# Final image's back stage: both layer norms move to VectorE, and its transposes, projection and gate matmuls get separate PSUM banks

A Trainium2 kernel in raw Bass, reviewed for correctness before it was run.

## The reference

~~~python
import numpy as np
import jax
import jax.numpy as jnp
def _softmax(x, axis=-1):
    return jax.nn.softmax(x, axis=axis)
def _gelu(x):
    return jax.nn.gelu(x, approximate=True)
def _silu(x):
    return jax.nn.silu(x)
def _sigmoid(x):
    return jax.nn.sigmoid(x)
def _layernorm(x, axis=-1, eps=1e-05):
    m = jnp.mean(x, axis=axis, keepdims=True)
    v = jnp.var(x, axis=axis, keepdims=True)
    return (x - m) / jnp.sqrt(v + eps)
def _scatter_add(tgt, idx, src, axis=0):
    return tgt.at[idx].add(src)
def _segment_sum(src, seg, n):
    return jax.ops.segment_sum(src, seg, n)
kernel_name = 'mk_metaformer_d1_conv_nhwc256_r4_3808c6'
def setup_inputs(seed: int=0):
    np.random.seed(seed)
    _w = jnp.asarray
    def _rec_inputs():
        import jax
        import jax.numpy as jnp
        _gk = jax.random.key(seed)
        x = -0.0003929 + 0.9999 * jax.random.normal(jax.random.fold_in(_gk, 1), (4, 32, 32, 64), jnp.float32)
        return x
    x = _rec_inputs()
    def _L0_conv_setup():
        import jax, jax.numpy as jnp
        import numpy as np
        from jax import lax
        def layer_norm(x, g, b, eps=1e-05):
            mu = jnp.mean(x, axis=-1, keepdims=True)
            var = jnp.var(x, axis=-1, keepdims=True)
            return (x - mu) / jnp.sqrt(var + eps) * g + b
        def selective_scan(u, delta, A, Bm, Cm, D):
            Bsz, L, d_inner = u.shape
            N = A.shape[1]
            def step(h, inp):
                u_t, d_t, B_t, C_t = inp
                dA = jnp.exp(d_t[..., None] * A)
                h = dA * h + (d_t * u_t)[..., None] * B_t[:, None, :]
                y = jnp.einsum('bdn,bn->bd', h, C_t)
                return (h, y)
            h0 = jnp.zeros((Bsz, d_inner, N), dtype=u.dtype)
            xs = (u.transpose(1, 0, 2), delta.transpose(1, 0, 2), Bm.transpose(1, 0, 2), Cm.transpose(1, 0, 2))
            _, ys = lax.scan(step, h0, xs)
            return ys.transpose(1, 0, 2) + u * D
        def mamba_block(x, in_proj_w, conv_w, conv_b, x_proj_w, dt_proj_w, dt_proj_b, A_log, D, out_proj_w):
            d_inner = in_proj_w.shape[0] // 2
            d_state = A_log.shape[1]
            dt_rank = dt_proj_w.shape[1]
            d_conv = conv_w.shape[-1]
            xz = x @ in_proj_w.T
            xi, z = jnp.split(xz, 2, axis=-1)
            xt = xi.transpose(0, 2, 1)
            kernel = conv_w[:, None, :]
            xc = lax.conv_general_dilated(xt, kernel, (1,), [(d_conv - 1, 0)], feature_group_count=d_inner, dimension_numbers=('NCH', 'OIH', 'NCH'))
            xc = xc + conv_b[None, :, None]
            xs = jax.nn.silu(xc).transpose(0, 2, 1)
            x_dbl = xs @ x_proj_w.T
            dt, Bm, Cm = jnp.split(x_dbl, [dt_rank, dt_rank + d_state], axis=-1)
            delta = jax.nn.softplus(dt @ dt_proj_w.T + dt_proj_b)
            A = -jnp.exp(A_log)
            y = selective_scan(xs, delta, A, Bm, Cm, D)
            y = y * jax.nn.silu(z)
            return y @ out_proj_w.T
        key = jax.random.key(seed)
        ks = jax.random.split(key, 12)
        B, H, W, C = (4, 32, 32, 64)
        d_state, d_conv, expand = (16, 4, 2)
        d_inner = expand * C
        dt_rank = int(np.ceil(C / 16))
        s = 0.02
        A = jnp.tile(jnp.arange(1, d_state + 1, dtype=jnp.float32)[None, :], (d_inner, 1))
        dt0 = jax.random.uniform(ks[9], (d_inner,), minval=0.001, maxval=0.1)
        return {'x': jax.random.normal(ks[0], (B, H, W, C), jnp.float32), 'ln_g': jnp.ones((C,), jnp.float32), 'ln_b': jnp.zeros((C,), jnp.float32), 'in_proj_w': jax.random.normal(ks[1], (2 * d_inner, C), jnp.float32) * s, 'conv_w': jax.random.normal(ks[2], (d_inner, d_conv), jnp.float32) * s, 'conv_b': jnp.zeros((d_inner,), jnp.float32), 'x_proj_w': jax.random.normal(ks[3], (dt_rank + 2 * d_state, d_inner), jnp.float32) * s, 'dt_proj_w': jax.random.normal(ks[4], (d_inner, dt_rank), jnp.float32) * dt_rank ** (-0.5), 'dt_proj_b': jnp.log(jnp.expm1(dt0)), 'A_log': jnp.log(A), 'D': jnp.ones((d_inner,), jnp.float32), 'out_proj_w': jax.random.normal(ks[5], (C, d_inner), jnp.float32) * s, 'proj_w': jax.random.normal(ks[6], (C, C), jnp.float32) * s, 'proj_b': jnp.zeros((C,), jnp.float32), 'skip_scale': jnp.ones((1,), jnp.float32)}
    _L0_conv_all = _L0_conv_setup()
    _L0_conv_in = {k: v for k, v in _L0_conv_all.items() if k in ('ln_g', 'ln_b', 'in_proj_w', 'conv_w', 'conv_b', 'x_proj_w', 'dt_proj_w', 'dt_proj_b', 'A_log', 'D', 'out_proj_w', 'proj_w', 'proj_b', 'skip_scale')}
    del _L0_conv_all
    def _L0_ffn_setup():
        import math
        import jax, jax.numpy as jnp
        import numpy as np
        CAPACITY_FACTOR = 1.25
        key = jax.random.key(seed)
        ks = jax.random.split(key, 5)
        B, L, D, F, E = (8, 2048, 64, 256, 8)
        h = jax.random.normal(ks[0], (B, L, D), dtype=jnp.float32)
        gate_w = jax.random.normal(ks[1], (D, E), dtype=jnp.float32) * 0.02
        gate_b = jnp.zeros((E,), dtype=jnp.float32)
        w1 = jax.random.normal(ks[2], (E, D, F), dtype=jnp.float32) * (1.0 / math.sqrt(D))
        b1 = jnp.zeros((E, F), dtype=jnp.float32)
        w2 = jax.random.normal(ks[3], (E, F, D), dtype=jnp.float32) * (1.0 / math.sqrt(F))
        b2 = jnp.zeros((E, D), dtype=jnp.float32)
        return {'h': h, 'gate_w': gate_w, 'gate_b': gate_b, 'w1': w1, 'b1': b1, 'w2': w2, 'b2': b2}
    _L0_ffn_all = _L0_ffn_setup()
    _L0_ffn_in = {k: v for k, v in _L0_ffn_all.items() if k in ('gate_w', 'gate_b', 'w1', 'b1', 'w2', 'b2')}
    del _L0_ffn_all
    return {'x': x, 'L0_conv_ln_g': _L0_conv_in['ln_g'], 'L0_conv_ln_b': _L0_conv_in['ln_b'], 'L0_conv_in_proj_w': _L0_conv_in['in_proj_w'], 'L0_conv_conv_w': _L0_conv_in['conv_w'], 'L0_conv_conv_b': _L0_conv_in['conv_b'], 'L0_conv_x_proj_w': _L0_conv_in['x_proj_w'], 'L0_conv_dt_proj_w': _L0_conv_in['dt_proj_w'], 'L0_conv_dt_proj_b': _L0_conv_in['dt_proj_b'], 'L0_conv_A_log': _L0_conv_in['A_log'], 'L0_conv_D': _L0_conv_in['D'], 'L0_conv_out_proj_w': _L0_conv_in['out_proj_w'], 'L0_conv_proj_w': _L0_conv_in['proj_w'], 'L0_conv_proj_b': _L0_conv_in['proj_b'], 'L0_conv_skip_scale': _L0_conv_in['skip_scale'], 'L0_ffn_gate_w': _L0_ffn_in['gate_w'], 'L0_ffn_gate_b': _L0_ffn_in['gate_b'], 'L0_ffn_w1': _L0_ffn_in['w1'], 'L0_ffn_b1': _L0_ffn_in['b1'], 'L0_ffn_w2': _L0_ffn_in['w2'], 'L0_ffn_b2': _L0_ffn_in['b2']}
def reference(x, L0_conv_ln_g, L0_conv_ln_b, L0_conv_in_proj_w, L0_conv_conv_w, L0_conv_conv_b, L0_conv_x_proj_w, L0_conv_dt_proj_w, L0_conv_dt_proj_b, L0_conv_A_log, L0_conv_D, L0_conv_out_proj_w, L0_conv_proj_w, L0_conv_proj_b, L0_conv_skip_scale, L0_ffn_gate_w, L0_ffn_gate_b, L0_ffn_w1, L0_ffn_b1, L0_ffn_w2, L0_ffn_b2):
    import jax
    import jax.numpy as jnp
    def _L0_conv_ref(x, ln_g, ln_b, in_proj_w, conv_w, conv_b, x_proj_w, dt_proj_w, dt_proj_b, A_log, D, out_proj_w, proj_w, proj_b, skip_scale):
        import jax, jax.numpy as jnp
        import numpy as np
        from jax import lax
        def layer_norm(x, g, b, eps=1e-05):
            mu = jnp.mean(x, axis=-1, keepdims=True)
            var = jnp.var(x, axis=-1, keepdims=True)
            return (x - mu) / jnp.sqrt(var + eps) * g + b
        def selective_scan(u, delta, A, Bm, Cm, D):
            Bsz, L, d_inner = u.shape
            N = A.shape[1]
            def step(h, inp):
                u_t, d_t, B_t, C_t = inp
                dA = jnp.exp(d_t[..., None] * A)
                h = dA * h + (d_t * u_t)[..., None] * B_t[:, None, :]
                y = jnp.einsum('bdn,bn->bd', h, C_t)
                return (h, y)
            h0 = jnp.zeros((Bsz, d_inner, N), dtype=u.dtype)
            xs = (u.transpose(1, 0, 2), delta.transpose(1, 0, 2), Bm.transpose(1, 0, 2), Cm.transpose(1, 0, 2))
            _, ys = lax.scan(step, h0, xs)
            return ys.transpose(1, 0, 2) + u * D
        def mamba_block(x, in_proj_w, conv_w, conv_b, x_proj_w, dt_proj_w, dt_proj_b, A_log, D, out_proj_w):
            d_inner = in_proj_w.shape[0] // 2
            d_state = A_log.shape[1]
            dt_rank = dt_proj_w.shape[1]
            d_conv = conv_w.shape[-1]
            xz = x @ in_proj_w.T
            xi, z = jnp.split(xz, 2, axis=-1)
            xt = xi.transpose(0, 2, 1)
            kernel = conv_w[:, None, :]
            xc = lax.conv_general_dilated(xt, kernel, (1,), [(d_conv - 1, 0)], feature_group_count=d_inner, dimension_numbers=('NCH', 'OIH', 'NCH'))
            xc = xc + conv_b[None, :, None]
            xs = jax.nn.silu(xc).transpose(0, 2, 1)
            x_dbl = xs @ x_proj_w.T
            dt, Bm, Cm = jnp.split(x_dbl, [dt_rank, dt_rank + d_state], axis=-1)
            delta = jax.nn.softplus(dt @ dt_proj_w.T + dt_proj_b)
            A = -jnp.exp(A_log)
            y = selective_scan(xs, delta, A, Bm, Cm, D)
            y = y * jax.nn.silu(z)
            return y @ out_proj_w.T
        B, H, W, C = x.shape
        xc = x.transpose(0, 3, 1, 2)
        L = H * W
        x_flat = xc.reshape(B, C, L).transpose(0, 2, 1)
        x_norm = layer_norm(x_flat, ln_g, ln_b)
        y = mamba_block(x_norm, in_proj_w, conv_w, conv_b, x_proj_w, dt_proj_w, dt_proj_b, A_log, D, out_proj_w)
        y = y + skip_scale * x_norm
        y = layer_norm(y, ln_g, ln_b)
        y = y @ proj_w.T + proj_b
        out = y.transpose(0, 2, 1).reshape(B, -1, H, W)
        return out.transpose(0, 2, 3, 1)
    def _L0_ffn_ref(h, gate_w, gate_b, w1, b1, w2, b2):
        import math
        import jax, jax.numpy as jnp
        import numpy as np
        CAPACITY_FACTOR = 1.25
        B, L, D = h.shape
        E = gate_w.shape[1]
        T = B * L
        C = max(1, math.ceil(CAPACITY_FACTOR * T / E))
        x = h.reshape(T, D)
        logits = x @ gate_w + gate_b
        probs = jax.nn.softmax(logits, axis=-1)
        idx = jnp.argmax(probs, axis=-1)
        prb = jnp.take_along_axis(probs, idx[:, None], axis=1)[:, 0]
        one_hot = jax.nn.one_hot(idx, E, dtype=jnp.float32)
        pos = (jnp.cumsum(one_hot, axis=0) * one_hot).sum(-1).astype(jnp.int32) - 1
        kept = pos < C
        pos_safe = jnp.where(kept, pos, C)
        buf = jnp.zeros((E, C, D), dtype=h.dtype).at[idx, pos_safe].set(x, mode='drop')
        hmid = jax.nn.relu(jnp.einsum('ecd,edf->ecf', buf, w1) + b1[:, None, :])
        ybuf = jnp.einsum('ecf,efd->ecd', hmid, w2) + b2[:, None, :]
        pos_g = jnp.minimum(pos, C - 1)
        y_tok = ybuf[idx, pos_g] * (prb * kept)[:, None]
        y = y_tok.reshape(B, L, D)
        y = jnp.nan_to_num(y, nan=0.0, posinf=10000.0, neginf=-10000.0)
        return y
    def _gn(v, G=32, eps=1e-05):
        B_, H_, W_, C_ = v.shape
        g = v.reshape(B_, H_, W_, G, C_ // G)
        m = jnp.mean(g, axis=(1, 2, 4), keepdims=True)
        s = jnp.var(g, axis=(1, 2, 4), keepdims=True)
        return ((g - m) / jnp.sqrt(s + eps)).reshape(v.shape)
    def _ln_c(v, eps=1e-06):
        m = jnp.mean(v, axis=-1, keepdims=True)
        s = jnp.var(v, axis=-1, keepdims=True)
        return (v - m) / jnp.sqrt(s + eps)
    def _ln_t(v, eps=1e-05):
        m = jnp.mean(v, axis=-1, keepdims=True)
        s = jnp.var(v, axis=-1, keepdims=True)
        return (v - m) / jnp.sqrt(s + eps)
    def _to_tokens(v):
        B_, H_, W_, C_ = v.shape
        return v.reshape(B_, H_ * W_, C_)
    def _from_tokens(t, like):
        return t.reshape(like.shape)
    x = x + _L0_conv_ref(_ln_c(x), L0_conv_ln_g, L0_conv_ln_b, L0_conv_in_proj_w, L0_conv_conv_w, L0_conv_conv_b, L0_conv_x_proj_w, L0_conv_dt_proj_w, L0_conv_dt_proj_b, L0_conv_A_log, L0_conv_D, L0_conv_out_proj_w, L0_conv_proj_w, L0_conv_proj_b, L0_conv_skip_scale)
    t = _to_tokens(x)
    t = t + _L0_ffn_ref(_ln_t(t), L0_ffn_gate_w, L0_ffn_gate_b, L0_ffn_w1, L0_ffn_b1, L0_ffn_w2, L0_ffn_b2)
    x = _from_tokens(t, x)
    return x
_drawn_inputs = setup_inputs
def setup_inputs(seed=0):
    import zlib
    import numpy as np
    out = dict(_drawn_inputs(seed))
    spreads = {'L0_conv_ln_g': (1.0, 0.2),
     'L0_conv_ln_b': (0.0, 0.1),
     'L0_conv_conv_b': (0.0, 0.8),
     'L0_conv_D': (1.0, 0.6),
     'L0_conv_proj_b': (0.0, 0.1),
     'L0_ffn_gate_b': (0.0, 0.1),
     'L0_ffn_b1': (0.0, 0.8),
     'L0_ffn_b2': (0.0, 0.694)}
    factors = {'L0_conv_in_proj_w': 8.0,
     'L0_conv_conv_w': 8.0,
     'L0_conv_x_proj_w': 8.0,
     'L0_conv_dt_proj_w': 8.0,
     'L0_conv_dt_proj_b': 8.0,
     'L0_conv_A_log': 8.0,
     'L0_conv_out_proj_w': 8.0}
    for name, (base, spread) in spreads.items():
        noise = np.random.default_rng([zlib.crc32(name.encode()), seed]).standard_normal(out[name].shape)
        drawn = base * np.exp(spread * noise) if base else spread * noise
        out[name] = jnp.asarray(drawn.astype(out[name].dtype))
    for name, factor in factors.items():
        out[name] = (out[name] * factor).astype(out[name].dtype)
    return out
~~~

## The kernel before

This version passed the check below.

Parts that the change does not touch are left out, as marked.

~~~python
from contextlib import ExitStack
import concourse.bass as bass
from concourse import mybir
ALU = mybir.AluOpType
ACT = mybir.ActivationFunctionType
AX = mybir.AxisListType.X
F32 = mybir.dt.float32
BF16 = mybir.dt.bfloat16
I32 = mybir.dt.int32
P = 128
B, H, W, C = 4, 32, 32, 64
L = H * W
T = L // P
DI = 2 * C
N = 16
R = 4
TAPS = 4
HALF = 512
E, F = 8, 256
CAP = (B * L * 5 // 4 + E - 1) // E
ET = CAP // P
LN_C_EPS, LN_EPS = 1e-6, 1e-5
R_ONE, R_RES, R_PRB, R_ID, ROW = C, C + 1, 2 * C + 1, 2 * C + 2, 2 * C + 3
NOWHERE = 1 << 20
SENT = 16 * T
class Chain:
    def __init__(self, eng, sem, turn, steps):
        self.eng, self.sem, self.base, self.steps, self.n = eng, sem, turn * steps, steps, 0
    def __call__(self, ins):
# ... lines 30 to 32 left out
        self.eng.wait_ge(self.sem, self.base + self.n)
    def end(self):
        assert self.n == self.steps, (self.n, self.steps)
def metaformer_layer(nc, x, ln_g, ln_b, in_proj_w, conv_w, conv_b, x_proj_w, dt_proj_w, dt_proj_b, A_log,
# ... lines 37 to 40 left out
    slots_dram = nc.dram_tensor("slots", (E * CAP, ROW), F32, kind="Internal").ap()
    with ExitStack() as ctx:
        def sb(name, shape, dt=F32):
            return ctx.enter_context(nc.sbuf_tensor(name, shape, dt))
        def sem(name):
            return ctx.enter_context(nc.semaphore(name))
        Bp = ctx.enter_context(nc.psum_tensor("Bp", [P, L], F32))
        Cp = ctx.enter_context(nc.psum_tensor("Cp", [P, L], F32))
        Yp = ctx.enter_context(nc.psum_tensor("Yp", [P, L], F32))
        M0 = ctx.enter_context(nc.psum_tensor("M0", [P, HALF], F32))
        M1 = ctx.enter_context(nc.psum_tensor("M1", [P, HALF], F32))
# ... lines 52 to 100 left out
        PW = sb("PW", [C + 1, C])
# ... lines 102 to 159 left out
        h1 = within(prod, 4 * CAP, 2, CAP)
        ye = within(dA, 0, 4, ET, C)
        yo = within(dA, 4 * ET * C, 2, ET, C)
        fin = within(dA, 2 * L, ET, C).bitcast(I32)
        x_first, x_rest = sem("x_first"), sem("x_rest")
        w_first, w_in, late_in = sem("w_first"), sem("w_in"), sem("late_in")
        pool_const, pool_init = sem("pool_const"), sem("pool_init")
        sel_done, taps_done = sem("sel_done"), sem("taps_done")
        conv_tr, conv_ev, w_fold, w_tr, w_ev, w_mm, w_ready, aneg_done, a_exp = map(
            sem, "conv_tr conv_ev w_fold w_tr w_ev w_mm w_ready aneg_done a_exp".split())
        n_sum, n_mean, n_xm, n_sq, n_var, n_rstd, n_z = map(sem, "n_sum n_mean n_xm n_sq n_var n_rstd n_z".split())
        (f_z, f_tr, f_top, f_mx, f_xcr, f_mz, f_zr, f_silu, f_gate, f_skx, f_bc, f_hi, f_rest, f_mid, f_lo, f_btr,
         f_parts, f_dt, f_am, f_abs, f_exp, f_one, f_ln, f_sq, f_less, f_high, f_pick, f_delta, f_du) = map(sem, (
             "f_z f_tr f_top f_mx f_xcr f_mz f_zr f_silu f_gate f_skx f_bc f_hi f_rest f_mid f_lo f_btr "
             "f_parts f_dt f_am f_abs f_exp f_one f_ln f_sq f_less f_high f_pick f_delta f_du").split())
        s_B, s_mul, s_dA, s_scan, s_C, s_ccp, s_pD, s_pP, s_sum = map(sem, (
            "s_B s_mul s_dA s_scan s_C s_ccp s_pD s_pP s_sum").split())
        (b_yt, b_yg, b_op, b_y2, b_sum, b_xm, b_sq, b_var, b_n2, b_tr, b_n2T, b_pr, b_t1, b_sum3, b_sq3,
         b_var3, b_h3, b_tr3, b_h3T, b_gate, b_ld, b_ex, b_oh, b_pos, b_idx, b_pool, b_dve, b_dve2, b_dve3, b_res, b_sent) = map(sem, (
             "b_yt b_yg b_op b_y2 b_sum b_xm b_sq b_var b_n2 b_tr b_n2T b_pr b_t1 b_sum3 b_sq3 "
             "b_var3 b_h3 b_tr3 b_h3T b_gate b_ld b_ex b_oh b_pos b_idx b_pool b_dve b_dve2 b_dve3 b_res b_sent").split())
        fill_done = sem("fill_done")
        e_in = [sem(f"e_in{e}") for e in range(E)]
        e_out = [sem(f"e_out{i}") for i in range(2)]
        e_zero, e_tr, e_xT, e_up, e_h0, e_h1, e_dn, e_y, e_yo, e_dve, e_diff = map(sem, (
            "e_zero e_tr e_xT e_up e_h0 e_h1 e_dn e_y e_yo e_dve e_diff").split())
        def at(buf, b):
            return buf[:, bass.ds(b, 1), :].rearrange("p b l -> p (b l)")
        def at_half(buf, b, q):
            return buf[:, bass.ds(b, 1), q * HALF:(q + 1) * HALF].rearrange("p b l -> p (b l)")
        def at_tiles(buf, b):
            return buf[:, bass.ds(b, 1), :, :].rearrange("p b t c -> p (b t) c")
        def over(col, n):
            return col.unsqueeze(2).broadcast_to([P, col.shape[1], n])
        def first(b):
            return isinstance(b, int) and b == 0
        def tiles(psum, n, k=T):
            return psum.rearrange("p (t c) -> p t c", t=k)[:, :, 0:n]
        HB = [slice(0, HALF), slice(HALF, L)]
        def bank(f, stage, q):
            if stage == "rows" or stage == "norm":
                return {"norm": (M0, M1), "rows": (M1,)}[stage][q][:, :]
            if not first(f):
                return (M1 if (stage, q) == ("conv", 0) else M0)[:, :]
            return {"conv": Yp, "gate": Cp, "step": Yp}[stage][:, HB[q]]
        def rows_psum(f):
            return bank(f, "rows", 0)[:, 0:T * 2 * N].rearrange("p (t r) -> p t r", t=T)
        block = ctx.enter_context(nc.Block())
        M0b = M0[:, :].bitcast(BF16)
        @block.sync
        def _(sp):
            sp.dma_start(xs_in[:, 0], x_dram[0]).then_inc(x_first, 16)
            for dst, src in ((wi[:, :, :], in_proj_w.rearrange("(h p) c -> p h c", p=P)), (cw[:, :], conv_w),
                             (gcol[:, :], ln_g.unsqueeze(1)), (bcol[:, :], ln_b.unsqueeze(1)),
                             (cb[:, :], conv_b.unsqueeze(1))):
                sp.dma_start(dst, src).then_inc(w_first, 16)
            for dst, src in ((dtb[:, :], dt_proj_b.unsqueeze(1)),
                             (xbc[:, :], x_proj_w[R:R + 2 * N, :]), (xdt[:, :], x_proj_w[0:R, :]),
# ... lines 218 to 222 left out
                             (b1r[:, :], b1.rearrange("e (h f) -> (e h) f", h=2))):
                sp.dma_start(dst, src).then_inc(w_in, 16)
            sp.dma_start(xs_in[:, 1:B], x_dram[1:B].rearrange("b p t c -> p b t c")).then_inc(x_rest, 16)
            for dst, src in ((gw[0:C, :], gate_w), (gw[C:C + 1, :], gate_b.unsqueeze(0)),
                             (w1s[0:C, :, :], w1.rearrange("e c f -> c e f")),
                             (w2s[:, :, :, :], w2.rearrange("e (h f) c -> f e h c", h=2)),
                             (b2s[:, :, :], b2.unsqueeze(0).broadcast_to([P, E, C]))):
                sp.dma_start(dst, src).then_inc(late_in, 16)
            sp.wait_ge(b_sent, 16 + SENT * B)
            for e in range(E):
                sp.dma_start(xe[e], slots_dram[e * CAP:(e + 1) * CAP, :].rearrange("(k p) r -> p k r", p=P)
                             ).then_inc(e_in[e], 16)
        @block.gpsimd
        def _(pool):
# ... lines 237 to 256 left out
            po.iota(ids[:, :, :], pattern=[[L, B], [P, T]], base=0, channel_multiplier=1).then_inc(pool_init, 1)
            pool.wait_ge(pool_init, 4)
            pool.wait_ge(fill_done, 1)
            po.affine_select(out=ident[:, :], in_=ident[:, :], compare_op=ALU.not_equal, fill=1.0, base=0,
                             pattern=[[-1, P]], channel_multiplier=1)
# ... lines 262 to 267 left out
            for k in range(3):
                po.affine_select(out=sel1[:, :], in_=sel1[:, :], compare_op=ALU.not_equal, fill=1.0, base=-32 * k,
                                 pattern=[[-1, 2 * N]], channel_multiplier=1).then_inc(pool_const, 1)
                pool.wait_ge(pool_const, k + 1)
            po.tensor_copy(revc[:, :, :], revi[:, :, :]).then_inc(pool_const, 1)
            pool.wait_ge(pool_const, 4)
            pool.wait_ge(fill_done, 2)
            po.dma_start(slots_dram.rearrange("(k p) r -> p k r", p=P),
                         fill[:, :].unsqueeze(1).broadcast_to([P, E * ET, ROW])).then_inc(b_sent, 16)
            def rstd(link, s, var_sum, o):
                link(po.tensor_tensor(s[:, o, :], s[:, var_sum, :], invC[:, 0:T], ALU.mult))
                link(po.tensor_tensor(s[:, o + 1, :], s[:, o, :], eps5[:, :], ALU.add))
                link(po.tensor_tensor(s[:, o + 2, :], s[:, o + 1, :], mhalf[:, 0:T], ALU.pow))
            def input_norm(k, b0, b1):
                c, m = slice(b0 * T, b1 * T), (b1 - b0) * T
                z, xin = (buf[:, b0:b1].rearrange("p b t c -> p (b t) c") for buf in (fz, xs_in))
                pool.wait_ge(n_sum, k + 1)
                po.tensor_tensor(fs[:, 1, c], fs[:, 0, c], invC[:, 0:m], ALU.mult).then_inc(n_mean, 1)
                pool.wait_ge(n_mean, k + 1)
                po.tensor_tensor(z, xin, over(fs[:, 1, c], C), ALU.subtract).then_inc(n_xm, 1)
                pool.wait_ge(n_var, k + 1)
                link = Chain(pool, n_rstd, k, 3)
                link(po.tensor_tensor(fs[:, 3, c], fs[:, 2, c], in_scale[:, 0:m], ALU.mult))
                link(po.tensor_tensor(fs[:, 4, c], fs[:, 3, c], in_eps[:, 0:m], ALU.add))
                link(po.tensor_tensor(fs[:, 5, c], fs[:, 4, c], mhalf[:, 0:m], ALU.pow))
                link.end()
                po.tensor_tensor(z, z, over(fs[:, 5, c], C), ALU.mult).then_inc(n_z, 1)
            def scan(s, n):
                j = n // 2
                pool.wait_ge(s_ccp, 8 * s + j + 1)
                pool.wait_ge(s_scan, 16 * s + n + 1)
                if not (first(s) and j < 2):
                    pool.wait_ge(s_sum, 16 * s + n - 3)
                po.tensor_tensor(prod[:, 2 + j % 2, :], h[:, 1 + j % 2, :], csb[:, j % 2, :],
                                 ALU.mult).then_inc(s_pP, 1)
            def front(f, n):
                if n == 2:
                    if first(f):
                        pool.wait_ge(f_z, 1)
                        pool.wait_ge(w_fold, 1)
                    po.tensor_tensor(at_tiles(fz, f), at_tiles(fz, f), gskip[:, :].unsqueeze(1).broadcast_to([P, T, C]),
                                     ALU.mult)
                    pool.drain()
                    po.tensor_tensor(at_tiles(skx, f), at_tiles(fz, f), bskip[:, :].unsqueeze(1).broadcast_to([P, T, C]),
                                     ALU.add).then_inc(f_skx, 1)
                if n == 13:
                    pool.wait_ge(f_ln, f + 1)
                    po.tensor_tensor(tabs[:, :], yt_free[:, :], tabs[:, :], ALU.subtract).then_inc(f_less, 1)
                    po.tensor_tensor(trel[:, :], trel[:, :], at(du, f), ALU.add).then_inc(f_high, 1)
            def back(g, n):
                if n in (3, 8):
                    k = 0 if n == 3 else 1
                    pool.wait_ge((b_sum, b_sum3)[k], g + 1)
                    o = 10 * k
                    link = Chain(pool, b_pool, 2 * g + k, 4)
                    link(po.tensor_tensor(bs[:, o + 1, :], bs[:, o, :], invC[:, 0:T], ALU.mult))
                    src = (y2[:, :, :], rows[:, :, R_RES:R_RES + C])[k]
                    po.tensor_tensor(bxm[:, :, :], src, over(bs[:, o + 1, :], C), ALU.subtract).then_inc(b_xm, 1)
                    pool.wait_ge(b_xm, 2 * g + k + 1)
                    po.tensor_tensor((n2, rows)[k][:, :, 0:C], bxm[:, :, :], bxm[:, :, :],
                                     ALU.mult).then_inc((b_sq, b_sq3)[k], 1)
                    links[k] = link
                if n in (4, 9):
                    k = 0 if n == 4 else 1
                    o = 10 * k
                    pool.wait_ge((b_var, b_var3)[k], g + 1)
                    link = links[k]
                    rstd(link, bs, o + 2, o + 3)
                    link.end()
                    dst = (n2[:, :, 0:C], rows[:, :, 0:C])[k]
                    po.tensor_tensor(dst, bxm[:, :, :], over(bs[:, o + 5, :], C),
                                     ALU.mult).then_inc((b_n2, b_h3)[k], 1)
                if n == 16:
                    pool.wait_ge(b_idx, g + 1)
                    po.tensor_tensor(slot[:, :], chosen[:, :], zero[:, :], ALU.add)
                    pool.drain()
                    for t in range(T):
                        po.indirect_dma_start(slots_dram[:, :], bass.IndirectOffsetOnAxis(ap=slot[:, t:t + 1], axis=0),
                                              rows[:, t, :], None, bounds_check=last_slot,
                                              oob_is_err=False).then_inc(b_sent, 16)
                    po.dma_start(out_dram[bass.ds(g, 1)].rearrange("b p t c -> p (b t) c"),
                                 rows[:, :, R_RES:R_RES + C]).then_inc(b_res, 16)
            links = [None, None]
            last_slot = po.to_reg(E * CAP - 1)
# ... lines 352 to 368 left out
            for n in range(17):
                back(B - 1, n)
            pool.wait_ge(b_res, 16 * B)
            for e in range(E):
                pool.wait_ge(e_yo, e + 1)
                for k in range(ET):
                    po.indirect_dma_start(out_rows, bass.IndirectOffsetOnAxis(
                        ap=xe[e][:, k, R_ID:R_ID + 1].bitcast(I32), axis=0), yo[:, e % 2, k, :], None,
                        bounds_check=B * L - 1, oob_is_err=False).then_inc(e_out[e % 2], 16)
            for i in range(2):
                pool.wait_ge(e_out[i], 16 * ET * len(range(i, E, 2)))
        @block.scalar
        def _(act):
# ... lines 382 to 384 left out
            def front(f, n):
# ... lines 386 to 410 left out
                else:
# ... lines 412 to 415 left out
                    if n in (5, 6):
                        q = n - 5
                        act.wait_ge(f_mz, 2 * f + q + 1)
                        ac.activation(at_half(sz, f, q), M0[:, :], ACT.Copy).then_inc(f_zr, 1)
                    if n == 7:
                        act.drain()
# ... lines 422 to 425 left out
                if n == 9 and not first(f) or n == 11.5:
                    act.wait_ge(f_bc, f + 1)
                    ac.activation(bc[:, :, 0, :], rows_psum(f), ACT.Copy).then_inc(f_hi, 1)
                if first(f) and n in (10, 11):
                    act.wait_ge(f_dt, n - 9)
# ... lines 431 to 439 left out
                if not first(f) and n in (10, 11):
                    q = n - 10
                    act.wait_ge(f_dt, 2 * f + q + 1)
                    ac.activation(tabs[:, HB[q]], bank(f, "step", q), ACT.Abs, bias=dtb[:, :])
                    ac.activation(trel[:, HB[q]], bank(f, "step", q), ACT.Relu, bias=dtb[:, :]).then_inc(f_am, 1)
                if not first(f) and n == 11:
                    act.drain()
# ... lines 447 to 449 left out
                if not first(f) and n == 12:
                    act.drain()
                    ac.activation(tabs[:, :], yt_free[:, :], ACT.Ln)
                    ac.activation(yt_free[:, :], yt_free[:, :], ACT.Copy, bias=-1.0).then_inc(f_ln, 1)
                    ac.activation(te[:, :], at(du, f), ACT.Square, scale=0.5 ** 0.5).then_inc(f_sq, 1)
                if n == 13:
                    act.wait_ge(f_btr, f + 1)
                    ac.activation(at(parts, f), M0b[0:96, :], ACT.Copy).then_inc(f_parts, 1)
            def decay(s, n):
                if n >= 3:
                    act.wait_ge(s_scan, 16 * s + n - 2)
                elif not first(s):
                    act.wait_ge(s_scan, 16 * s - (15 - n) % 3)
                ac.activation(dA[:, n % 3, :], delta[:, :], ACT.Exp, scale=aneg[:, n:n + 1]).then_inc(s_dA, 1)
            def scan(s, n):
                if n + 2 < 16:
                    decay(s, n + 2)
                if n % 2:
                    j = n // 2
                    act.wait_ge(s_C, 16 * s + n + 1)
                    if not (first(s) and j < 2):
                        act.wait_ge(s_pP, 8 * s + j - 1)
                    ac.activation(csb[:, j % 2, :], Cp[:, :], ACT.Copy).then_inc(s_ccp, 1)
            def back(g, n):
                if n in (5, 6, 10, 11):
                    k, q = n // 10, (n - 5) % 5
                    act.wait_ge((b_tr, b_tr3)[k], 2 * g + q + 1)
                    ac.activation(bT[:, HB[q]], M1[0:C + 1, :], ACT.Copy).then_inc((b_n2T, b_h3T)[k], 1)
                if n == 14:
                    act.wait_ge(b_ld, g + 1)
                    ac.activation(lex[:, :, :], ld[:, :, :], ACT.Exp).then_inc(b_ex, 1)
            ac.preload_act_table(ACT.Silu)
            def input_norm(k, b0, b1):
                act.wait_ge(n_xm, k + 1)
                ac.activation(squares[:, b0 * T:b1 * T, :], fz[:, b0:b1].rearrange("p b t c -> p (b t) c"),
                              ACT.Square).then_inc(n_sq, 1)
            input_norm(0, 0, 1)
            for n in range(8):
                front(0, n)
            act.wait_ge(w_in, 16 * 13)
            ac.activation(aneg[:, :], alog[:, :], ACT.Exp).then_inc(a_exp, 1)
            input_norm(1, 1, B)
            for n in (10, 11, 11.5, 12, 13):
                front(0, n)
            act.wait_ge(aneg_done, 1)
            def step(s, has_front, has_back):
# ... lines 496 to 512 left out
            def channels(e):
                act.wait_ge(e_tr, e + 1)
                if e >= 2:
                    act.wait_ge(e_up, 2 * (e - 1))
                ac.activation(xT[0:C, e % 2, :], Bp[0:C, 0:CAP], ACT.Copy).then_inc(e_xT, 1)
            channels(0)
            for e in range(E):
                act.wait_ge(e_up, 2 * e + 1)
                if e >= 2:
                    act.wait_ge(e_dn, e - 1)
                ac.activation(h0[:, e % 2, :], Cp[:, 0:CAP], ACT.Relu, bias=b1c[:, 2 * e:2 * e + 1]).then_inc(e_h0, 1)
                act.wait_ge(e_up, 2 * e + 2)
                ac.activation(h1[:, e % 2, :], Yp[:, 0:CAP], ACT.Relu,
# ... lines 526 to 529 left out
        def _(pe):
            te_ = nc.tensor
            idn = ident[:, :]
            def conv_weights():
# ... lines 534 to 537 left out
                te_.transpose(Cp[:, 0:128], taps[:, 0:2, :].rearrange("p k c -> p (k c)"), idn)
                te_.transpose(Cp[:, 128:256], taps[:, 2:4, :].rearrange("p k c -> p (k c)"), idn).then_inc(conv_tr, 1)
            def other_weights():
                te_.transpose(Bp[:, 384:416], xbc[:, :], ident[0:2 * N, 0:2 * N])
                te_.transpose(Bp[0:R, 512:640], dtw[:, :], idn)
                te_.transpose(Bp[:, 640:704], wo[:, :], ident[0:C, 0:C])
                te_.transpose(Bp[0:C, 704:768], pw[:, :], ident[0:C, 0:C])
                te_.transpose(Bp[:, 768:784], b1r[:, :], ident[0:2 * E, 0:2 * E]).then_inc(w_tr, 1)
            def weight_products():
                pe.wait_ge(w_ev, 1)
                te_.matmul(Bp[:, 0:P], xdt[:, :], dtwT[:, :], start=True, stop=True)
                te_.matmul(Bp[0:C + 1, 784:784 + C], gfold[:, :], pwT[:, :], start=True, stop=False)
                te_.matmul(Bp[0:C + 1, 784:784 + C], last1[:, :], pb[:, :], start=False, stop=True).then_inc(w_mm, 1)
                pe.wait_ge(w_ready, 1)
            def front(f, n):
# ... lines 553 to 578 left out
                if n in (9, 10):
# ... lines 580 to 582 left out
                    else:
                        if q == 0:
                            pe.wait_ge(f_zr, 2 * f)
                        else:
                            pe.wait_ge(f_am, 2 * f - 1)
                    te_.matmul(bank(f, "step", q), wdt[:, :], at_half(u, f, q), start=True, stop=True).then_inc(f_dt, 1)
                if n == 8:
                    pe.wait_ge(f_silu, f + 1)
                    if not (isinstance(f, int) and f <= 1):
                        pe.wait_ge(b_t1, f - 1)
                    for t in range(T):
                        ins = te_.matmul(bank(f, "rows", 0)[:, t * 2 * N:(t + 1) * 2 * N], yt_free[:, t * P:(t + 1) * P], bcT[:, :],
                                         start=True, stop=True)
                    ins.then_inc(f_bc, 1)
                if n == 12:
# ... lines 598 to 603 left out
                    ins.then_inc(f_btr, 1)
            def spread(dst, row, s, done):
                for q in range(2):
                    ins = te_.matmul(dst[:, HB[q]], sel[:, row, :], at_half(parts, s, q), start=True, stop=True)
                ins.then_inc(done, 1)
            def add_state(s, n):
                j = n // 2
# ... lines 611 to 621 left out
                if n + 2 < 16:
                    spread_B(s, n + 2)
                if n + 1 < 16:
                    pe.wait_ge((s_pD, s_ccp)[n % 2], 8 * s + n // 2 + 1)
                    spread(Cp, N + n + 1, s, s_C)
            def back(g, n):
                if n == 1:
                    pe.wait_ge(b_yg, g + 1)
                    for t in range(T):
                        ins = te_.matmul(M0[:, t * C:(t + 1) * C], yt[:, t * P:(t + 1) * P], woT[:, :], start=True,
                                         stop=True)
                    ins.then_inc(b_op, 1)
                if n in (4, 5, 10, 11):
                    k, q = n // 10, (n - 4) % 6
                    if q == 0:
                        pe.wait_ge((b_n2, b_h3)[k], g + 1)
                        pe.wait_ge((b_y2, b_t1)[k], g + 1)
                    else:
                        pe.wait_ge((b_n2T, b_h3T)[k], 2 * g + 1)
                    src = (n2, rows)[k]
                    for t in range(4):
                        ins = te_.transpose(M1[0:C + 1, t * P:(t + 1) * P], src[:, 4 * q + t, 0:C + 1], idn)
                    ins.then_inc((b_tr, b_tr3)[k], 1)
                if n == 6:
                    pe.wait_ge(b_n2T, 2 * g + 2)
                    for t in range(T):
                        ins = te_.matmul(M1[:, t * C:(t + 1) * C], bT[:, t * P:(t + 1) * P], PW[:, :], start=True,
                                         stop=True)
                    ins.then_inc(b_pr, 1)
                if n == 12:
                    pe.wait_ge(late_in, 16 * 5)
                    pe.wait_ge(b_h3T, 2 * g + 2)
                    for t in range(T):
                        ins = te_.matmul(M1[:, t * E:(t + 1) * E], bT[:, t * P:(t + 1) * P], gw[:, :], start=True,
                                         stop=True)
                    ins.then_inc(b_gate, 1)
                if n == 14:
                    pe.wait_ge(b_oh, g + 1)
                    te_.matmul(M1[:, T * E:2 * T * E], tri[:, :], oh[:, :, 1:T + 1], start=True, stop=False,
                               skip_group_check=True)
                    te_.matmul(M1[:, T * E:2 * T * E], ones[:, :], before[:, :, 0:T], start=False, stop=True,
                               skip_group_check=True).then_inc(b_pos, 1)
            conv_weights()
            for n in range(7):
                front(0, n)
            pe.wait_ge(w_fold, 1)
            other_weights()
            weight_products()
            for n in (9, 10, 8, 12):
                front(0, n)
            pe.wait_ge(sel_done, 1)
            sums = [[], [0], []] + [[n - 2] for n in range(3, 12)] + [[], [10], [11], [12]]
# ... lines 674 to 709 left out
            for n in range(17):
                back(B - 1, n)
            def turn(e):
                pe.wait_ge(e_in[e], 16)
                if e:
# ... lines 715 to 750 left out
        def _(dve):
            ve = nc.vector
            X = mybir.AxisListType.X
# ... lines 754 to 757 left out
            def input_squares(k, c):
                dve.wait_ge(n_sq, k + 1)
                ve.reduce_sum(fs[:, 2, c], squares[:, c, :], X).then_inc(n_var, 1)
            def normed_tiles(f):
                dve.wait_ge(n_z, 1 if first(f) else 2)
                ve.tensor_copy(zt[:, :, 0:C], at_tiles(fz, f)).then_inc(f_z, 1)
            def front(f, n):
                if n == 9:
                    dve.wait_ge(f_hi, f + 1)
                    ve.tensor_tensor(rest[:, :, :], rows_psum(f), bc[:, :, 0, :], ALU.subtract).then_inc(f_rest, 1)
                    dve.wait_ge(f_rest, f + 1)
                    ve.tensor_copy(bc[:, :, 1, :], rest[:, :, :]).then_inc(f_mid, 1)
                    dve.wait_ge(f_mid, f + 1)
                    ve.tensor_tensor(bc[:, :, 2, :], rest[:, :, :], bc[:, :, 1, :], ALU.subtract).then_inc(f_lo, 1)
                if n == 14:
                    if first(f):
                        dve.wait_ge(f_ln, 1)
                        ve.tensor_tensor(tabs[:, :], bx[:, 1, :], tabs[:, :], ALU.subtract).then_inc(f_less, 1)
                    dve.wait_ge(f_less, f + 1)
                    dve.wait_ge(f_sq, f + 1)
# ... lines 778 to 780 left out
                if n == 15:
                    dve.wait_ge(f_pick, f + 1)
                    dve.wait_ge(f_high, f + 1)
                    if not first(f):
                        dve.wait_ge(s_dA, 16 * f)
                    ve.tensor_tensor(delta[:, :], trel[:, :], tabs[:, :], ALU.subtract).then_inc(f_delta, 1)
                    dve.wait_ge(f_delta, f + 1)
                    ve.tensor_tensor(at(du, f), delta[:, :], at(u, f), ALU.mult).then_inc(f_du, 1)
            def drive(s, n):
                dve.wait_ge(s_B, 16 * s + n + 1)
                ve.tensor_tensor(bx[:, n % 2, :], Bp[:, :], at(du, s), ALU.mult).then_inc(s_mul, 1)
            def scan(s, n):
                j, own = n // 2, n % 2 == 0
                hb = h[:, 0 if own else 1 + j % 2, :]
                if not own and not (first(s) and j < 2):
                    dve.wait_ge(s_pP, 8 * s + j - 1)
                dve.wait_ge(s_mul, 16 * s + n + 1)
                dve.wait_ge(s_dA, 16 * s + n + 1)
                ve.tensor_tensor_scan(hb, dA[:, n % 3, :], bx[:, n % 2, :], 0.0, ALU.mult, ALU.add).then_inc(s_scan, 1)
                if n + 1 < 16:
                    drive(s, n + 1)
                if own:
                    dve.wait_ge(s_scan, 16 * s + n + 1)
                    dve.wait_ge(s_C, 16 * s + n + 1)
                    if not (first(s) and j < 2):
                        dve.wait_ge(s_sum, 16 * s + n - 3)
                    ve.tensor_tensor(prod[:, j % 2, :], Cp[:, :], hb, ALU.mult).then_inc(s_pD, 1)
            def back(g, n):
                if n == 0:
                    dve.wait_ge(s_sum, 16 * g + 16)
                    ve.scalar_tensor_tensor(yt[:, :], at(u, g), Dcol[:, :], Yp[:, :], ALU.mult,
                                            ALU.add).then_inc(b_yt, 1)
                    dve.wait_ge(b_yt, g + 1)
                    dve.wait_ge(f_gate, g + 1)
                    ve.tensor_tensor(yt[:, :], yt[:, :], at(sz, g), ALU.mult).then_inc(b_yg, 1)
                if n == 2:
                    dve.wait_ge(b_op, g + 1)
                    dve.wait_ge(f_skx, g + 1)
                    ve.tensor_tensor(y2[:, :, :], tiles(M0[:, :], C), at_tiles(skx, g), ALU.add).then_inc(b_y2, 1)
                    dve.wait_ge(b_y2, g + 1)
                    ve.reduce_sum(bs[:, 0, :], y2[:, :, :], X).then_inc(b_sum, 1)
                if n in (3, 8):
                    k = n // 8
                    dve.wait_ge((b_sq, b_sq3)[k], g + 1)
                    ve.reduce_sum(bs[:, 10 * k + 2, :], (n2, rows)[k][:, :, 0:C], X).then_inc((b_var, b_var3)[k], 1)
                if n == 7:
                    dve.wait_ge(b_pr, g + 1)
                    dve.wait_ge(b_sent, 16 + SENT * g)
                    if not first(g):
                        dve.wait_ge(b_res, 16 * g)
                    t1 = rows[:, :, R_RES:R_RES + C]
                    ve.tensor_tensor(t1, tiles(M1[:, :], C), at_tiles(xs_in, g), ALU.add).then_inc(b_t1, 1)
                    dve.wait_ge(b_t1, g + 1)
                    ve.reduce_sum(bs[:, 10, :], t1, X).then_inc(b_sum3, 1)
                if n == 13:
                    link = Chain(dve, b_dve, g, 3)
                    lg = tiles(M1[:, 0:T * E], E)
                    dve.wait_ge(b_gate, g + 1)
                    link(ve.tensor_reduce(bs[:, 20, :], lg, X, ALU.max))
                    ve.tensor_tensor(ld[:, :, :], lg, over(bs[:, 20, :], E), ALU.subtract).then_inc(b_ld, 1)
                    dve.wait_ge(b_ld, g + 1)
                    link(ve.scalar_tensor_tensor(lrev[:, :, :], ld[:, :, :], 0.0, revc[:, :, :], ALU.is_equal,
                                                 ALU.mult))
                    link(ve.tensor_reduce(bs[:, 21, :], lrev[:, :, :], X, ALU.max))
                    link.end()
                    link = Chain(dve, b_dve2, g, 2)
                    link(ve.tensor_tensor(oh[:, :, 1:T + 1].rearrange("p e t -> p t e"), lrev[:, :, :],
                                          over(bs[:, 21, :], E), ALU.is_equal))
                    ve.tensor_tensor_scan(before[:, :, :].rearrange("p e t -> p (e t)"),
                                          resets[:, :, :].rearrange("p e t -> p (e t)"),
                                          oh[:, :, :].rearrange("p e t -> p (e t)"), 0.0, ALU.mult,
                                          ALU.add).then_inc(b_oh, 1)
                    dve.wait_ge(b_oh, g + 1)
                    link(ve.tensor_copy(oh[:, :, 0:1], before[:, :, T:T + 1]))
                    link.end()
                if n == 15:
                    dve.wait_ge(b_ex, g + 1)
                    link = Chain(dve, b_dve3, g, 7)
                    link(ve.reduce_sum(bs[:, 22, :], lex[:, :, :], X))
# ... lines 860 to 862 left out
                    link(ve.tensor_scalar(bs[:, 23, :], bs[:, 21, :], -float(CAP), float(E * CAP), ALU.mult, ALU.add))
                    dve.wait_ge(b_pos, g + 1)
                    link(ve.tensor_tensor(lpo[:, :, :], M1[:, T * E:2 * T * E].rearrange("p (e t) -> p t e", e=E),
                                          oh[:, :, 1:T + 1].rearrange("p e t -> p t e"), ALU.mult))
# ... lines 867 to 870 left out
                    link.end()
                    ve.tensor_tensor(chosen[:, :], bs[:, 26, :], bs[:, 25, :], ALU.add).then_inc(b_idx, 1)
            one, rest_of_x = slice(0, T), slice(T, B * T)
            ve.memset(w1s[C:P, :, :], 0.0)
# ... lines 875 to 890 left out
            ve.tensor_scalar(gskip[:, :], gskip[:, :], skcol[:, :], None, ALU.mult)
            ve.tensor_scalar(bskip[:, :], bskip[:, :], skcol[:, :], None, ALU.mult).then_inc(w_fold, 1)
            input_sum(1, rest_of_x)
            dve.wait_ge(w_tr, 1)
# ... lines 895 to 899 left out
            ve.tensor_copy(wdt[:, :], Bp[:, 0:P])
            ve.tensor_copy(PW[:, :], Bp[0:C + 1, 784:784 + C]).then_inc(w_ready, 1)
            ve.tensor_copy(sel[:, :, :], sel1[:, :].unsqueeze(2).broadcast_to([96, 2 * N, P])).then_inc(sel_done, 1)
            dve.wait_ge(a_exp, 1)
            ve.tensor_scalar(aneg[:, :], aneg[:, :], -1.0, None, ALU.mult).then_inc(aneg_done, 1)
            for q in range(2):
                dve.wait_ge(f_abs, q + 1)
                ve.tensor_scalar(trel[:, HB[q]], bank(0, "step", q), dtb[:, :], 0.0, ALU.add, ALU.max)
            input_squares(1, rest_of_x)
            dve.wait_ge(f_exp, 1)
            ve.tensor_scalar(bx[:, 0, :], at(du, 0), 1.0, None, ALU.add).then_inc(f_one, 1)
            dve.wait_ge(f_one, 1)
            ve.tensor_scalar(bx[:, 1, :], bx[:, 0, :], -1.0, None, ALU.add)
            ve.tensor_tensor(trel[:, :], trel[:, :], at(du, 0), ALU.add).then_inc(f_high, 1)
            dve.wait_ge(f_high, 1)
            for n in (9, 14, 15):
# ... lines 916 to 937 left out
            for e in range(E):
# ... lines 939 to 941 left out
                ve.tensor_tensor(y, tiles((M0, M1)[e % 2][:, 0:ET * C], C, ET),
                                 b2s[:, e, :].unsqueeze(1).broadcast_to([P, ET, C]), ALU.add).then_inc(e_y, 1)
                dve.wait_ge(e_y, e + 1)
                link(ve.tensor_tensor(y, y, xe[e][:, :, R_PRB:R_PRB + 1].broadcast_to([P, ET, C]), ALU.mult))
                ve.tensor_tensor(diff, y, y, ALU.subtract).then_inc(e_diff, 1)
                ve.tensor_scalar(cl, y, 1e4, -1e4, ALU.min, ALU.max)
                link(ve.tensor_tensor(ok, y, y, ALU.is_equal))
# ... lines 949 to 952 left out
                if e >= 2:
                    dve.wait_ge(e_out[e % 2], 16 * ET * (e // 2))
                ve.tensor_tensor(yo[:, e % 2], cl, xe[e][:, :, R_RES:R_RES + C], ALU.add).then_inc(e_yo, 1)
                link(ve.tensor_copy(ok[:, 0:1, 0:1], cl[:, 0:1, 0:1]))
                link.end()
_INS = ['x', 'L0_conv_ln_g', 'L0_conv_ln_b', 'L0_conv_in_proj_w', 'L0_conv_conv_w', 'L0_conv_conv_b',
# ... lines 959 to 961 left out
_OUTS = [((4, 32, 32, 64), 'float32')]
def kernel(**inputs):
# ... lines 964 to 969 left out
    for name in _INS:
        a = _np.ascontiguousarray(inputs[name])
        arrays[f"in_{name}_dram"] = a
        args.append(nc.dram_tensor(f"in_{name}_dram", a.shape, _mybir.dt.from_np(a.dtype), kind="ExternalInput").ap())
    for i, (shape, dtype) in enumerate(_OUTS):
        dt = _mybir.dt.from_np(_np.dtype(dtype))
        args.append(nc.dram_tensor(f"out_{i}_dram", shape, dt, kind="ExternalOutput").ap())
# ... lines 977 to 981 left out
~~~

## The change

After the last scan nothing overlaps the back stage of the last image, so its latency is exposed. For that image only, the change runs both layer norms as one VectorE chain and leaves just the `pow` step on GpSimd, which removes several cross-engine hops. It also puts the two transpose halves in M1 and M0, the projection in Bp and the gate logits in Cp, all of them free by then. PE can then transpose the second half while ScalarE evacuates the first, and can start each matmul group once half of `bT` is ready.

~~~diff
--- before.py
+++ after.py
@@ -174,11 +174,11 @@
              "f_parts f_dt f_am f_abs f_exp f_one f_ln f_sq f_less f_high f_pick f_delta f_du").split())
         s_B, s_mul, s_dA, s_scan, s_C, s_ccp, s_pD, s_pP, s_sum = map(sem, (
             "s_B s_mul s_dA s_scan s_C s_ccp s_pD s_pP s_sum").split())
         (b_yt, b_yg, b_op, b_y2, b_sum, b_xm, b_sq, b_var, b_n2, b_tr, b_n2T, b_pr, b_t1, b_sum3, b_sq3,
-         b_var3, b_h3, b_tr3, b_h3T, b_gate, b_ld, b_ex, b_oh, b_pos, b_idx, b_pool, b_dve, b_dve2, b_dve3, b_res, b_sent) = map(sem, (
+         b_var3, b_h3, b_tr3, b_h3T, b_gate, b_ld, b_ex, b_oh, b_pos, b_idx, b_pool, b_dve, b_dve2, b_dve3, b_res, b_sent, l_dve, l_var, l_rstd) = map(sem, (
              "b_yt b_yg b_op b_y2 b_sum b_xm b_sq b_var b_n2 b_tr b_n2T b_pr b_t1 b_sum3 b_sq3 "
-             "b_var3 b_h3 b_tr3 b_h3T b_gate b_ld b_ex b_oh b_pos b_idx b_pool b_dve b_dve2 b_dve3 b_res b_sent").split())
+             "b_var3 b_h3 b_tr3 b_h3T b_gate b_ld b_ex b_oh b_pos b_idx b_pool b_dve b_dve2 b_dve3 b_res b_sent l_dve l_var l_rstd").split())
         fill_done = sem("fill_done")
         e_in = [sem(f"e_in{e}") for e in range(E)]
         e_out = [sem(f"e_out{i}") for i in range(2)]
         e_zero, e_tr, e_xT, e_up, e_h0, e_h1, e_dn, e_y, e_yo, e_dve, e_diff = map(sem, (
@@ -192,8 +192,14 @@
         def over(col, n):
             return col.unsqueeze(2).broadcast_to([P, col.shape[1], n])
         def first(b):
             return isinstance(b, int) and b == 0
+        def last(g):
+            return isinstance(g, int) and g == B - 1
+        def back_bank(g, stage, q=0):
+            if last(g):
+                return {"turn": (M1[:, :], M0[:, :])[q], "proj": Bp[:, 0:HALF], "gate": Cp[:, 0:HALF]}[stage]
+            return M1[:, :]
         def tiles(psum, n, k=T):
             return psum.rearrange("p (t c) -> p t c", t=k)[:, :, 0:n]
         HB = [slice(0, HALF), slice(HALF, L)]
         def bank(f, stage, q):
@@ -314,9 +320,14 @@
                     pool.wait_ge(f_ln, f + 1)
                     po.tensor_tensor(tabs[:, :], yt_free[:, :], tabs[:, :], ALU.subtract).then_inc(f_less, 1)
                     po.tensor_tensor(trel[:, :], trel[:, :], at(du, f), ALU.add).then_inc(f_high, 1)
             def back(g, n):
-                if n in (3, 8):
+                if last(g) and n in (4, 9):
+                    k = n // 9
+                    pool.wait_ge(l_var, k + 1)
+                    po.tensor_tensor(bs[:, 10 * k + 5, :], bs[:, 10 * k + 4, :], mhalf[:, 0:T],
+                                     ALU.pow).then_inc(l_rstd, 1)
+                if not last(g) and n in (3, 8):
                     k = 0 if n == 3 else 1
                     pool.wait_ge((b_sum, b_sum3)[k], g + 1)
                     o = 10 * k
                     link = Chain(pool, b_pool, 2 * g + k, 4)
@@ -326,9 +337,9 @@
                     pool.wait_ge(b_xm, 2 * g + k + 1)
                     po.tensor_tensor((n2, rows)[k][:, :, 0:C], bxm[:, :, :], bxm[:, :, :],
                                      ALU.mult).then_inc((b_sq, b_sq3)[k], 1)
                     links[k] = link
-                if n in (4, 9):
+                if not last(g) and n in (4, 9):
                     k = 0 if n == 4 else 1
                     o = 10 * k
                     pool.wait_ge((b_var, b_var3)[k], g + 1)
                     link = links[k]
@@ -473,9 +484,9 @@
             def back(g, n):
                 if n in (5, 6, 10, 11):
                     k, q = n // 10, (n - 5) % 5
                     act.wait_ge((b_tr, b_tr3)[k], 2 * g + q + 1)
-                    ac.activation(bT[:, HB[q]], M1[0:C + 1, :], ACT.Copy).then_inc((b_n2T, b_h3T)[k], 1)
+                    ac.activation(bT[:, HB[q]], back_bank(g, "turn", q)[0:C + 1], ACT.Copy).then_inc((b_n2T, b_h3T)[k], 1)
                 if n == 14:
                     act.wait_ge(b_ld, g + 1)
                     ac.activation(lex[:, :, :], ld[:, :, :], ACT.Exp).then_inc(b_ex, 1)
             ac.preload_act_table(ACT.Silu)
@@ -636,24 +647,31 @@
                     if q == 0:
                         pe.wait_ge((b_n2, b_h3)[k], g + 1)
                         pe.wait_ge((b_y2, b_t1)[k], g + 1)
                     else:
-                        pe.wait_ge((b_n2T, b_h3T)[k], 2 * g + 1)
+                        if not last(g):
+                            pe.wait_ge((b_n2T, b_h3T)[k], 2 * g + 1)
                     src = (n2, rows)[k]
                     for t in range(4):
-                        ins = te_.transpose(M1[0:C + 1, t * P:(t + 1) * P], src[:, 4 * q + t, 0:C + 1], idn)
+                        ins = te_.transpose(back_bank(g, "turn", q)[0:C + 1, t * P:(t + 1) * P], src[:, 4 * q + t, 0:C + 1], idn)
                     ins.then_inc((b_tr, b_tr3)[k], 1)
                 if n == 6:
-                    pe.wait_ge(b_n2T, 2 * g + 2)
                     for t in range(T):
-                        ins = te_.matmul(M1[:, t * C:(t + 1) * C], bT[:, t * P:(t + 1) * P], PW[:, :], start=True,
+                        if t == 0 and last(g):
+                            pe.wait_ge(b_n2T, 2 * g + 1)
+                        if t == (T // 2 if last(g) else 0):
+                            pe.wait_ge(b_n2T, 2 * g + 2)
+                        ins = te_.matmul(back_bank(g, "proj")[:, t * C:(t + 1) * C], bT[:, t * P:(t + 1) * P], PW[:, :], start=True,
                                          stop=True)
                     ins.then_inc(b_pr, 1)
                 if n == 12:
                     pe.wait_ge(late_in, 16 * 5)
-                    pe.wait_ge(b_h3T, 2 * g + 2)
                     for t in range(T):
-                        ins = te_.matmul(M1[:, t * E:(t + 1) * E], bT[:, t * P:(t + 1) * P], gw[:, :], start=True,
+                        if t == 0 and last(g):
+                            pe.wait_ge(b_h3T, 2 * g + 1)
+                        if t == (T // 2 if last(g) else 0):
+                            pe.wait_ge(b_h3T, 2 * g + 2)
+                        ins = te_.matmul(back_bank(g, "gate")[:, t * E:(t + 1) * E], bT[:, t * P:(t + 1) * P], gw[:, :], start=True,
                                          stop=True)
                     ins.then_inc(b_gate, 1)
                 if n == 14:
                     pe.wait_ge(b_oh, g + 1)
@@ -804,8 +822,18 @@
                     dve.wait_ge(s_C, 16 * s + n + 1)
                     if not (first(s) and j < 2):
                         dve.wait_ge(s_sum, 16 * s + n - 3)
                     ve.tensor_tensor(prod[:, j % 2, :], Cp[:, :], hb, ALU.mult).then_inc(s_pD, 1)
+            def last_norm(k, src, dst, done):
+                link, o = Chain(dve, l_dve, k, 4), 10 * k
+                link(ve.tensor_scalar(bs[:, o + 1, :], bs[:, o, :], 1.0 / C, None, ALU.mult))
+                link(ve.tensor_tensor(bxm[:, :, :], src, over(bs[:, o + 1, :], C), ALU.subtract))
+                link(ve.tensor_tensor(dst, bxm[:, :, :], bxm[:, :, :], ALU.mult))
+                link(ve.reduce_sum(bs[:, o + 2, :], dst, X))
+                link.end()
+                ve.tensor_scalar(bs[:, o + 4, :], bs[:, o + 2, :], 1.0 / C, LN_EPS, ALU.mult, ALU.add).then_inc(l_var, 1)
+                dve.wait_ge(l_rstd, k + 1)
+                ve.tensor_tensor(dst, bxm[:, :, :], over(bs[:, o + 5, :], C), ALU.mult).then_inc(done, 1)
             def back(g, n):
                 if n == 0:
                     dve.wait_ge(s_sum, 16 * g + 16)
                     ve.scalar_tensor_tensor(yt[:, :], at(u, g), Dcol[:, :], Yp[:, :], ALU.mult,
@@ -818,9 +846,12 @@
                     dve.wait_ge(f_skx, g + 1)
                     ve.tensor_tensor(y2[:, :, :], tiles(M0[:, :], C), at_tiles(skx, g), ALU.add).then_inc(b_y2, 1)
                     dve.wait_ge(b_y2, g + 1)
                     ve.reduce_sum(bs[:, 0, :], y2[:, :, :], X).then_inc(b_sum, 1)
-                if n in (3, 8):
+                    if last(g):
+                        dve.wait_ge(b_sum, g + 1)
+                        last_norm(0, y2[:, :, :], n2[:, :, 0:C], b_n2)
+                if not last(g) and n in (3, 8):
                     k = n // 8
                     dve.wait_ge((b_sq, b_sq3)[k], g + 1)
                     ve.reduce_sum(bs[:, 10 * k + 2, :], (n2, rows)[k][:, :, 0:C], X).then_inc((b_var, b_var3)[k], 1)
                 if n == 7:
@@ -828,14 +859,17 @@
                     dve.wait_ge(b_sent, 16 + SENT * g)
                     if not first(g):
                         dve.wait_ge(b_res, 16 * g)
                     t1 = rows[:, :, R_RES:R_RES + C]
-                    ve.tensor_tensor(t1, tiles(M1[:, :], C), at_tiles(xs_in, g), ALU.add).then_inc(b_t1, 1)
+                    ve.tensor_tensor(t1, tiles(back_bank(g, "proj"), C), at_tiles(xs_in, g), ALU.add).then_inc(b_t1, 1)
                     dve.wait_ge(b_t1, g + 1)
                     ve.reduce_sum(bs[:, 10, :], t1, X).then_inc(b_sum3, 1)
+                    if last(g):
+                        dve.wait_ge(b_sum3, g + 1)
+                        last_norm(1, t1, rows[:, :, 0:C], b_h3)
                 if n == 13:
                     link = Chain(dve, b_dve, g, 3)
-                    lg = tiles(M1[:, 0:T * E], E)
+                    lg = tiles(back_bank(g, "gate")[:, 0:T * E], E)
                     dve.wait_ge(b_gate, g + 1)
                     link(ve.tensor_reduce(bs[:, 20, :], lg, X, ALU.max))
                     ve.tensor_tensor(ld[:, :, :], lg, over(bs[:, 20, :], E), ALU.subtract).then_inc(b_ld, 1)
                     dve.wait_ge(b_ld, g + 1)
~~~

## The check

The check is the build for the chip, then a run in the instruction-level simulator with its race detector on. The run must end, and the outputs must be finite and agree with the reference within bounds. The ways it can end:

A. it passes
B. a data race: two accesses to the same memory (SBUF, PSUM or DRAM) that nothing orders, a PSUM bank conflict among them
C. a semaphore race: a wait that different increments can meet, or an increment or clear that is not ordered with a wait and can change what the wait sees
D. deadlock or hang: instructions wait on each other for ever, whether the build finds the cycle, the simulator stops, or the run times out
E. NaN or inf turns up in an output or on the way
F. wrong values: finite, but they differ from the reference by more than the check allows
G. a read of memory that was never written or still holds another tile's data, or an access out of bounds
H. the build refuses the kernel: no space, an operand or instruction that the hardware rules do not allow, or a check of the builder such as low-precision accumulation
I. the chip stops the program with an error

## The review, before the run

**Scope.** `last(g)` needs the Python int 3. In the visible engines only the tail `back(B - 1, n)` supplies it. For every other trip the new branches reduce to the old code: `back_bank` returns `M1[:, :]`, and the `b_n2T` and `b_h3T` waits sit at t=0 with `2 * g + 2`.

**Cross-engine cycle.** In the tail, VectorE at n=2 raises `l_var` to 1 and then waits `l_rstd` 1. GpSimd does nothing at n=0..3 and waits `l_var` 1 at n=4 (`k = n // 9` gives 0, then 1 at n=9). The second round starts at VectorE n=7, after `b_pr`. That needs PE n=6, then ScalarE n=5 and 6, then PE n=4 and 5, then `b_n2` and `b_y2`, all of which come from VectorE n=2. There is no cycle. GpSimd's earlier work needs only VectorE work that precedes the tail.

**Counts.**
- `Chain(dve, l_dve, k, 4)` has four links, with bases 0 and 4, so it waits 1..4 and then 5..8.
- `b_sum` and `b_sum3` reach 4 from VectorE, and VectorE waits 4.
- `b_n2` and `b_h3` get three increments from GpSimd and the fourth from VectorE. PE's wait for 4 needs all of them. The fourth cannot overtake the third, because VectorE's tail follows `b_gate` of image 2, which follows PE's wait for 3.
- `b_xm`, `b_sq`, `b_var` and `b_pool` end lower than before. Their only visible waiters are inside the branches now skipped.
- Three more semaphores bring the total to about 119 of the core's 256.

**VectorE chain.** Each dependent step waits on its predecessor through `link`. The subtract reads y2 after `b_y2`, or t1 after `b_t1`. The final write of `dst` follows the `reduce_sum` that read it, because the fourth link waits. `bs` rows `o + 4` and `o + 5` are handed over by `l_var` and `l_rstd`. GpSimd's image-2 uses of `bxm`, `n2` and `bs` come before VectorE's through `b_h3`, PE, ScalarE, PE and `b_gate`. `rows` is overwritten only after `b_sent` reaches 16 + 128·3 = 400 and `b_res` reaches 48.

**PSUM, bank by bank.**
- M1, first transposes: PE has waited for `b_n2`, which VectorE raises after reading image 2's positions.
- M0, n=5: the last reader is VectorE's y2 add, and PE waited `b_y2` 4 at n=4. Dropping the `b_n2T` wait is sound because ScalarE is reading M1, a different bank.
- Bp bank 0, projection: the last reader is `drive(3, 15)`, completed before `b_yg`.
- Cp bank 0, gate: ScalarE's last `csb` copy leads through `s_ccp`, GpSimd, `s_pP`, PE and `s_sum` 64 to VectorE and `b_yg`.
- M1 and M0 again at n=10 and 11: PE already waited `b_n2T` 7 and 8 inside n=6.
- M1 positions at n=14: PE already waited `b_h3T` 8.
- Expert reuse of Bp, Cp, M0 and M1: `turn(0)` waits `e_in[0]`, which follows every scatter, hence `b_idx` and all VectorE reads here.

The Trainium skill's PSUM page treats concurrent access by two engines to one bank and quadrant as a collision. No such pair appears.

**Half-split matmuls.** Tiles t=0..3 read `bT` columns 0..511 after count 7. Tiles t=4..7 read 512..1023 after count 8. ScalarE fills `HB[0]` then `HB[1]`, so PE reads and ScalarE writes are disjoint. ScalarE's later overwrite waits `b_tr3`, which PE raises after the projection.

**Shapes and initialisation.** `Bp[:, 0:HALF]` is 8×64, the gate uses 8×8 columns, and each transpose half fills all 512 columns of 65 partitions. The single-index slice `[0:C + 1]` on a two-dimensional access pattern is ordinary. `skip_group_check` stays where the position group accumulates.

**Numerics.** 1/64 is exact, both epsilons are 1e-5 as before, and `pow` stays on GpSimd. Routing inputs should not move noticeably.

**Least trust.** The omitted ScalarE and VectorE tails deserve the least trust. They must call `back(B - 1, n)` with an int and must not wait on the reduced semaphores or touch Bp or Cp. The visible PE and GpSimd tails support that reading.

A 0.90, B 0.03, C 0.02, D 0.02, E 0.003, F 0.012, G 0.005, H 0.007, I 0.003

Forecast: A

## The result

The version passed the check.

## Which parts matter

Each of these was run through the same check:

- the change without its part at lines 640 to 648 (from `pe.wait_ge((b_n2T, b_h3T)[k], 2 * g + 1)`) of the kernel before: gave wrong values ("output 0 (4, 32, 32, 64): relative error 2.924e-01 (under 2e-2 is asked for); farthest at (3, 21, 1, 60): -2.4191479682922363 for -0.10577800869941711")
- the change without its part at lines 822 to 837 (from `if n in (3, 8):`) of the kernel before: deadlocked ("DeadlockException: Deadlock detected! / simulate(): machine quiescent with 20 timeline(s) still parked — deadlock: /   core 0 I-1001: parked on DeviceAcquire { device: Engine { engine: Activation, component: WAIT_STAGE }, role: OTHER, parts: DeviceParts { mask: 65535, mode: 0 } }")

## Why

The change holds for two reasons. Every place that moved to a new bank or engine for image 3 moved on both the writing and the reading side, and the waits that remain still cover each reuse.

**Bank pairing.** For g = 3, PE writes through `back_bank`, and ScalarE and VectorE read through it. The transpose halves are in M1 and M0, the projection is in Bp and the gate logits are in Cp.

The first left-out run tests this pairing. Without the part at lines 640 to 648, PE puts both transposes and the projection into M1 again. ScalarE still copies its second half from M0, which holds the old out-projection. VectorE still reads the projection from Bp, which holds spread B rows. All of that memory was written and is ordered, so the result is finite but wrong: relative error 2.924e-01, worst at an element of image 3.

**Handover of the norm.** In code order:
- VectorE calls `last_norm` at n=2 and n=7.
- GpSimd's n=3 and n=8 branch is skipped for the last image, and its n=4 and n=9 branch does only the `pow`.

`last_norm` raises `l_var` to k + 1, GpSimd waits for that and raises `l_rstd`, and VectorE waits `l_rstd` k + 1.

The second left-out run removes the VectorE side, its reads of Bp and Cp included. VectorE then reaches the old n=3 wait, `dve.wait_ge((b_sq, b_sq3)[k], g + 1)`, which asks for 4. GpSimd's increment sits in the skipped branch, so `b_sq` stops at 3. GpSimd goes on to n=4 and waits for `l_var`, which only `last_norm` raises. PE waits for `b_n2` 4, and ScalarE, which by the code needs `b_tr` 7, waits behind PE. The simulator reports 20 parked timelines and prints one on Activation.

**Counts with two writers.** `b_n2` and `b_h3` take three increments from GpSimd and the fourth from VectorE. VectorE's tail follows image 2's `dve.wait_ge(b_gate, g + 1)`. PE raises `b_gate` only after its own waits for 3 on both semaphores, so the fourth increment cannot stand in for an earlier one.

**Dropped wait between transpose halves.** PE skips the `b_n2T`/`b_h3T` wait at q = 1 because that half goes to M0 while ScalarE reads M1. M0's last reader, the `y2` add, is covered by the `b_y2` wait at n=4. At n=11 it is ScalarE's copy, covered by `pe.wait_ge(b_n2T, 2 * g + 2)` inside n=6. Dropping the wait while both halves stayed in M1 would let PE overwrite a bank under ScalarE's read (not run). The Trainium skill's PSUM page calls simultaneous access to one bank and quadrant by two engines a collision.

**Half-started matmuls.** Tiles 0 to 3 read `bT` columns 0 to 511 after count 7. Tiles 4 to 7 read the rest after count 8, once `t` is `T // 2`. Releasing all eight at 7 would read columns ScalarE may still be writing (not run).

**Scratch reuse.** `dst` holds the squares and then the result. The fourth `link` orders the `reduce_sum` before the final write. Leaving that link out is not run.

**Not settled.** Neither run isolates a single wait. The gate's move to Cp on the PE side was in place in both runs. The ScalarE and VectorE tail loops are not printed. ScalarE's must pass an int, because PE writes the second half to M0 and the output is right. VectorE's must too, because GpSimd's tail waits for `l_var`, which only `last_norm` raises, and the run ended.

## On a chip

No chip run is shown, so neither correctness nor any latency gain on hardware is established. The Trainium skill's PSUM page says a chip raises an error when two engines touch one bank and quadrant at once. By the printed code the concurrent PE and ScalarE work uses different tensors: PE writes M0 while ScalarE reads M1, and writes Bp or Cp while ScalarE reads M0. M1 and M0 are each a full 2 KiB bank in size, and the simulator's race detector raised nothing.

## The review in hindsight

The forecast was right. What decided it was following each last-image path through every engine instead of one. The review matched GpSimd's `l_var` wait against VectorE's `last_norm`, and it listed the last reader of each new bank before PE's write.

Its remark that `b_xm`, `b_sq`, `b_var` and `b_pool` end lower, and that their "only visible waiters are inside the branches now skipped", is the point the deadlocked run exposes. Put the old VectorE branch back and it asks for a `b_sq` value that is never reached.

The bank list likewise matches the run with wrong values, where only PE's transposes and projection were put back. The review named the unprinted ScalarE and VectorE tails as the least trusted place, a fair reserve. The pass answers the int question for ScalarE, whose second-half read has to be from M0, and for VectorE, which has to raise `l_var`. The list of shorter counts leaves out `b_sq3` and `b_var3`, whose visible waiters sit in the same skipped branches; no other flaw stands out. The semaphore total of about 119 agrees with the printed names.

## What to carry to other kernels

When one trip of a loop is special-cased across several engines, check that every engine switches on the same condition. A side left on the old bank gave finite wrong values here with no race report, and a side left on the old semaphores gave a deadlock. For each semaphore that loses increments on that trip, find all its waiters. When a wait is dropped because the buffer moved, name the last reader of the new bank and the wait that covers it.
